# A change to a kernel

A Trainium2 kernel in raw Bass. Each change is traced through the code before it is run; then its result is given, and at the end why.

## The inputs

From the reference program:

~~~python
kernel_name = 'mk_xattn_ffn_d1_seqx_r2_7f987c'
~~~

The reference program's inputs, by name, type and shape:

~~~text
x: float32 [8, 512, 512]
ctx_1024: float32 [8, 77, 512]
_lenS2: int32 [8]
L0_xattn_Wq: float32 [512, 512]
L0_xattn_Wk: float32 [512, 512]
L0_xattn_Wv: float32 [512, 512]
L0_xattn_Wo: float32 [512, 512]
L0_ffn_gw1: float32 [128, 512]
L0_ffn_gb1: float32 [128]
L0_ffn_gw2: float32 [8, 128]
L0_ffn_gb2: float32 [8]
L0_ffn_qWm: float32 [512, 512]
L0_ffn_qU: float32 [8, 512, 16]
L0_ffn_qS: float32 [8, 16]
L0_ffn_qV: float32 [8, 16, 512]
L0_ffn_qb: float32 [512]
L0_ffn_kWm: float32 [512, 512]
L0_ffn_kU: float32 [8, 512, 16]
L0_ffn_kS: float32 [8, 16]
L0_ffn_kV: float32 [8, 16, 512]
L0_ffn_kb: float32 [512]
L0_ffn_vWm: float32 [512, 512]
L0_ffn_vU: float32 [8, 512, 16]
L0_ffn_vS: float32 [8, 16]
L0_ffn_vV: float32 [8, 16, 512]
L0_ffn_vb: float32 [512]
L0_ffn_oWm: float32 [512, 512]
L0_ffn_oU: float32 [8, 512, 16]
L0_ffn_oS: float32 [8, 16]
L0_ffn_oV: float32 [8, 16, 512]
L0_ffn_ob: float32 [512]
~~~

## The kernel

This version passes the check below. Parts that the changes do not touch are left out, as marked.

~~~python
from contextlib import ExitStack
import concourse.bass as bass
from concourse import mybir
ALU = mybir.AluOpType
ACT = mybir.ActivationFunctionType
AX = mybir.AxisListType
F32 = mybir.dt.float32
F32R = mybir.dt.float32r
I32 = mybir.dt.int32
U32 = mybir.dt.uint32
P = 128
B, S, D = 8, 512, 512
H, DH = 16, 32
NK = 77
NKP = NK + 1
E, R = 8, 16
DC = D // P
TT = S // P
HJ = H // DC
SCALE = float(DH) ** -0.5
MASKED = -1e20 * float(DH) ** 0.5
EPS = 1e-5
MASK_ROW, SHIFT_ROW = 3 * DH, 3 * DH + 1
# ... lines 24 to 73 stand in the diff
    if name == "load":
        n |= {"x_loaded": 16, "v1_loaded": 16}
    if name == "context":
        n |= {"v1_kept": 16 * B}
# ... lines 78 to 109 stand in the diff
        for key, k in increments(step).items():
            n[key] = n.get(key, 0) + k
    return n
class Count:
    def __init__(self, base, each=None, b=0):
        self.base, self.each, self.b, self.here = base, each or {}, b, {}
    def at(self, name, k=0):
        k += self.here.get(name, 0) + self.base.get(name, 0)
        return self.b * self.each[name] + k if self.each.get(name) else k
    def some(self, name, k=0):
        return self.at(name, k) >= 1 if not self.each else True
# ... lines 121 to 142 left out
def cross_and_mixture_attention(nc, x, ctxT, lens, Wq1, Wk1, Wv1, Wo1, gw1T, gb1, gw2T, gb2,
                                WmT, U, V, SV, qkb, vb, ob, ident, keypos, expert, rowcoef, out, v1_kept_hbm):
    ctx = ExitStack()
    with ctx:
        def sb(name, shape, dt=F32):
            return ctx.enter_context(nc.sbuf_tensor(name, shape, dt))
# ... lines 149 to 163 left out
        ones = sb("ones", [P, P])
# ... lines 165 to 168 left out
        x1 = sb("x1", [P, TT, D])
        kept = sb("kept", [P, TT, D])
        xhat = sb("xhat", [P, TT, D])
        XT = sb("XT", [P, DC, S])
# ... lines 173 to 175 left out
        Wvo = sb("Wvo", [P, DC, D])
        keys1 = sb("keys1", [P, DC, HJ, NKP], F32R)
        k1_hi = sb("k1_hi", [P, DC, NK], F32R)
# ... lines 179 to 185 stand in the diff
        probs = sb("probs", [P, 2 * HJ, S])
        inv_sum = sb("inv_sum", [P, S])
        negmax = sb("negmax", [P, P])
        shift = sb("shift", [HJ * TT, 2, P], F32R)
        bn = sb("bn", [P, TT, 6])
# ... lines 191 to 196 stand in the diff
        logits = sb("logits", [P, E])
        top = sb("top", [P, 8])
# ... lines 199 to 216 left out
        acc = bank("acc", 1)
        den = bank("den", 1)
        names = sorted({k for s in (PROLOGUE, BODY, EPILOGUE) for k in totals(s)})
        sems = {name: sem(name) for name in names}
# ... lines 221 to 223 left out
        consts_made = sem("consts_made")
        mask_step = sem("mask_step")
        def walk(engine, loop, handlers):
            pro, each = totals(PROLOGUE), totals(BODY)
            def segment(steps, count, before):
                banks = Banks(before)
                for step in steps:
                    if step[0] in handlers:
                        handlers[step[0]](count, step, banks)
                    elif bank_uses(step):
                        banks.last = (banks.last + bank_uses(step))[-2:]
                        banks.n += len(bank_uses(step))
                    count.advance(step)
            def row(n):
                return n
            c = Count({})
            c.row, c.ahead = None, row(0)
            segment(PROLOGUE, c, "")
            with loop(0, B - 1) as b:
                c = Count(pro, each, b)
                c.row, c.ahead = b, b + 1
                segment(BODY, c, "**")
            c = Count({k: pro.get(k, 0) + (B - 1) * each.get(k, 0) for k in {**pro, **each}})
            c.row, c.ahead = B - 1, None
            segment(EPILOGUE, c, "**")
# ... lines 249 to 252 left out
        def _(sp):
# ... lines 254 to 264 left out
                    sp.wait_ge(sems["pv_done"], c.at("pv_done"))
                sp.dma_start(x1[:], x[rows(c.ahead, 1)].rearrange("a (t p) d -> p (a t) d", p=P))\
                  .then_inc(sems["x_loaded"], 16)
                if c.row is not None:
                    sp.dma_start(V1[0:NK, :], v1_kept_hbm[rows(c.ahead, 1)].rearrange("a k d -> k (a d)"))\
                      .then_inc(sems["v1_loaded"], 16)
            def context(c, step, banks):
# ... lines 272 to 286 left out
                    sp.wait_ge(sems["dve_evacuated"], c.at("dve_evacuated", 2 * DC + b + 1))
                    sp.dma_start(v1_kept_hbm[b], xhat[0:NK, b % TT, :]).then_inc(sems["v1_kept"], 16)
                sp.wait_ge(sems["v1_kept"], 16 * B)
                sp.dma_start(V1[0:NK, :], v1_kept_hbm[0]).then_inc(sems["v1_loaded"], 16)
            def weff(c, step, banks):
                nxt = (step[1] + 1) % 4
                if step[1] == OP and c.ahead is None:
                    return
                for dc in range(DC):
# ... lines 296 to 301 stand in the diff
                    row = SHIFT_ROW + part
                    sp.dma_start(qs[row:row + 1, step[2] % 2, :, :].rearrange("p j (t n) -> p (j t) n", n=P)
                                 .bitcast(F32), shift[:, part, :].bitcast(F32))\
                      .then_inc(sems["shift_moved"], 16)
            def out2(c, step, banks):
                t = step[1]
# ... lines 308 to 314 stand in the diff
        def _(pool):
            for n, (what, value) in enumerate((
                    (ones[:], 1.0), (minus_half[:], -0.5), (negmax[:], 0.0),
                    (qs[MASK_ROW:MASK_ROW + 1, :, :, :].bitcast(F32), 1.0),
                    (ks[MASK_ROW:ROWS, :, :, :].bitcast(F32), 1.0),
                    (ks[MASK_ROW:MASK_ROW + 1, :, :, :].bitcast(F32), 0.0))):
# ... lines 321 to 327 stand in the diff
                    .then_inc(sems["rstd_ready"], 1)
            def residual(c, step, banks):
                pool.wait_ge(sems["dve_evacuated"], c.at("dve_evacuated"))
                if c.row is None:
                    pool.wait_ge(weights_loaded, 16 * 13)
                else:
                    pool.wait_ge(sems["out_stored"], c.at("out_stored"))
# ... lines 335 to 341 stand in the diff
            def xpose(c, step, banks):
                for t in range(TT):
                    p, _ = banks.next("A", c.at, {"A": 0, "D": 0})
                    act.wait_ge(sems["bank_full"], c.at("bank_full", t + 1))
                    nc.scalar.activation(XT[:, :, t * P:(t + 1) * P],
                                         pj[:, p, :].rearrange("p (c n) -> p c n", c=DC),
                                         ACT.Copy).then_inc(sems["act_evacuated"], 1)
            def exponentials(c, half, job, kt, done):
                keys = P if half == MIX else NK
                side = (kt if half == MIX else job) % 2
                read = kt - 1
                if c.some("pv_done", read):
                    act.wait_ge(sems["pv_done"], c.at("pv_done", read))
                for j in range(HJ):
# ... lines 356 to 366 stand in the diff
                for j in range(HJ):
                    src = pj[j * DH:(j + 1) * DH, p, :]
                    dst = stack[0:DH, slot, j, :]
                    if half == MIX:
                        ins = nc.scalar.activation(dst, src, ACT.Identity,
                                                   bias=qkb_sb[j * DH:(j + 1) * DH, w, job:job + 1])
# ... lines 373 to 387 stand in the diff
                    act.wait_ge(weights_loaded, 16 * 13)
                act.wait_ge(sems["bank_full"], c.at("bank_full", 1))
                nc.scalar.activation(hidden[:], pj[:, p, 0:1], ACT.Relu, bias=gb1_sb[:], scale=1.0 / S)\
                    .then_inc(sems["act_evacuated"], 1)
# ... lines 392 to 405 stand in the diff
            for b in range(B):
                nc.vector.tensor_scalar(valid[:, b, :], keypos_sb[:], lens_f[:, b:b + 1], None, ALU.is_lt)\
                    .then_inc(mask_step, 1)
            dve.wait_ge(mask_step, B + 1)
# ... lines 410 to 413 left out
            def context(c, step, banks):
# ... lines 415 to 419 left out
                        dve.wait_ge(sems["bank_full"], n)
# ... lines 421 to 424 left out
                            .then_inc(sems["dve_evacuated"], 1)
# ... lines 426 to 428 left out
                    dve.wait_ge(sems["bank_full"], n)
# ... lines 430 to 432 left out
                        .then_inc(sems["dve_evacuated"], 1)
            def keys1_stack(c, step, banks):
# ... lines 435 to 440 left out
                    dve.wait_ge(sems["dve_evacuated"], c.at("dve_evacuated"))
                else:
                    dve.wait_ge(sems["pv_done"], c.at("pv_done", -1))
# ... lines 444 to 456 left out
                for j in range(HJ):
                    then(nc.vector.tensor_copy(keys1[DH:2 * DH, :, j, 0:NK],
                                               k1_lo[j * DH:(j + 1) * DH].bitcast(F32)))
                for half in range(3):
                    a, b = ((0, 2), (2, 3), (3, 4))[half]
# ... lines 462 to 478 stand in the diff
                dve.wait_ge(sems["bank_full"], c.at("bank_full"))
                if c.row is None and step[0] == "ln1":
                    dve.wait_ge(sems["v1_kept"], 16 * B)
# ... lines 482 to 509 stand in the diff
                for j in range(HJ):
                    dve.wait_ge(sems["hi_done"], c.at("hi_done", j + 1))
# ... lines 512 to 516 left out
                        .then_inc(sems["dve_evacuated" if j == HJ - 1 else "lo_step"], 1)
            def shift_parts(c, step, banks):
                p, _ = banks.next("D", c.at, {"A": 0, "D": 0})
                dve.wait_ge(sems["bank_full"], c.at("bank_full", 1))
                if c.some("shift_moved"):
                    dve.wait_ge(sems["shift_moved"], c.at("shift_moved"))
                nc.vector.tensor_copy(shift[:, 0, :], pj[0:HJ * TT, p, 0:P]).then_inc(sems["shift_hi"], 1)
# ... lines 524 to 542 stand in the diff
                    .then_inc(sems["vs_ready"], 1)
            def weff(c, step, banks):
# ... lines 545 to 548 left out
                for dc in range(DC):
                    b, _ = banks.next("D", c.at, {"A": 0, "D": 0})
                    dve.wait_ge(sems[f"wm_loaded{dc}"], c.at(f"wm_loaded{dc}", 16))
                    dve.wait_ge(sems["bank_full"], c.at("bank_full", dc + 1))
                    nc.vector.tensor_tensor(dst[:, dc, :], pj[:, b, :], wm_ring[:, dc, :], ALU.add)\
                        .then_inc(sems["dve_evacuated"], 1)
# ... lines 555 to 561 stand in the diff
            def out1(c, step, banks):
                for t in range(TT):
                    p, _ = banks.next("D", c.at, {"A": 0, "D": 0})
# ... lines 565 to 570 stand in the diff
                dve.wait_ge(sems["residual_kept"], c.at("residual_kept"))
                dve.wait_ge(sems["bank_full"], c.at("bank_full", 1))
# ... lines 573 to 580 stand in the diff
                nc.vector.tensor_scalar(hiddenB[:], ones[:], hidden[:, 0:1], None, ALU.mult)\
                    .then_inc(sems["gate_step"], 1)
            def gate_top(c, step, banks):
                p, _ = banks.next("D", c.at, {"A": 0, "D": 0})
# ... lines 585 to 588 left out
                    ins.then_inc(sems["gate_step"], 1)
                    wait = settle if n == 1 else dve.wait_ge
                    wait(sems["gate_step"], c.at("gate_step", n))
                dve.wait_ge(sems["bank_full"], c.at("bank_full", 1))
                nc.vector.tensor_tensor(logits[:], pj[:, p, 0:E], gb2_sb[:], ALU.add)\
                    .then_inc(sems["dve_evacuated"], 1)
                settle(sems["dve_evacuated"], c.at("dve_evacuated", 1))
# ... lines 596 to 604 left out
                step_done(nc.vector.tensor_tensor(g[:, 7:9], sel[:], g[:, 5:7], ALU.mult))
                step_done(nc.vector.tensor_tensor(g[:, 9:10], g[:, 7:8], g[:, 8:9], ALU.add))
# ... lines 607 to 614 stand in the diff
            pe.wait_ge(consts_loaded, 64)
            pe.wait_ge(consts_made, 6)
# ... lines 617 to 621 left out
            def context(c, step, banks):
# ... lines 623 to 631 left out
                        mm.then_inc(sems["bank_full"], 1)
                for b in range(B):
                    p = take(c, banks, "D", used)
                    for dc in range(DC):
                        mm = nc.tensor.matmul(pj[0:NK, p, :], ctxT_sb[:, dc, b * NK:(b + 1) * NK],
                                              Wv1_sb[:, dc, :], start=(dc == 0), stop=(dc == DC - 1))
                    mm.then_inc(sems["bank_full"], 1)
            def xpose(c, step, banks):
                used = {"A": 0, "D": 0}
                for t in range(TT):
                    p = take(c, banks, "A", used)
                    pe.wait_ge(sems["xhat_ready"], c.at("xhat_ready", t + 1 - TT))
                    for dc in range(DC):
# ... lines 645 to 665 stand in the diff
                    else:
                        for j in range(HJ):
                            mm = nc.tensor.matmul(sc[:, n % 2, j * NKP:(j + 1) * NKP],
                                                  qs[0:MASK_ROW + 1, slot, j, n * P:(n + 1) * P],
                                                  keys1[0:MASK_ROW + 1, job, j, :], start=True, stop=True)
                        mm.then_inc(sems["scores_full"], 1)
            def scores_transposed(c, half, job, kt, j, done):
                slot = job % 2
                if kt == 0 and j == 0:
                    pe.wait_ge(sems["shift_moved"], c.at("shift_moved"))
                if c.some("exp_done", done - 1):
                    pe.wait_ge(sems["exp_done"], c.at("exp_done", done - 1))
                keys = P if half == MIX else NK
                lhsT = (ks[0:ROWS, slot, j, kt * P:(kt + 1) * P] if half == MIX
# ... lines 680 to 748 stand in the diff
                pe.wait_ge(sems["vs_ready"], c.at("vs_ready"))
                for dc in range(DC):
                    b = take(c, banks, "D", used)
                    nc.tensor.matmul(pj[:, b, :], vs[:, p % 2, dc * P:(dc + 1) * P], U_sb[:, p, :],
                                     start=True, stop=True).then_inc(sems["bank_full"], 1)
            def vproj(c, step, banks):
                used = {"A": 0, "D": 0}
                pe.wait_ge(sems["act_evacuated"], c.at("act_evacuated"))
                pe.wait_ge(sems["dve_evacuated"], c.at("dve_evacuated"))
                for t in range(TT):
                    p = take(c, banks, "D", used)
                    for dc in range(DC):
# ... lines 761 to 767 stand in the diff
                for dc in range(DC):
                    mm = nc.tensor.matmul(pj[:, p, :], srcT[:, dc, t * P:(t + 1) * P], W[:, dc, :],
                                          start=(dc == 0), stop=(dc == DC - 1))
                mm.then_inc(sems["bank_full"], 1)
            def out1(c, step, banks):
                used = {"A": 0, "D": 0}
                pe.wait_ge(sems["normed"], c.at("normed"))
# ... lines 775 to 782 stand in the diff
                pe.wait_ge(sems["gate_step"], c.at("gate_step"))
                for dc in range(DC):
                    mm = nc.tensor.matmul(pj[:, p, 0:1], gw1T_sb[:, dc, :], pooled[:, dc:dc + 1],
                                          start=(dc == 0), stop=(dc == DC - 1))
                mm.then_inc(sems["bank_full"], 1)
            def gate_top(c, step, banks):
                p = take(c, banks, "D", {"A": 0, "D": 0})
# ... lines 790 to 797 stand in the diff
    import numpy as np
    import concourse.bacc as bacc
    from concourse.bass_utils import run_bass_kernel_spmd
    w = {k.removeprefix("L0_ffn_"): np.asarray(v) for k, v in ffn.items()}
    at = np.arange(P)
# ... lines 803 to 833 left out
~~~

## The check

Each version is built for the chip and then run in the instruction-level simulator with its race detector on. The run must end, and the outputs must be finite and agree with the reference within bounds. A version can fail by a data race, a semaphore race, a deadlock, NaN or inf, wrong values, a read of memory that it has not written, or a refusal by the build. The simulator fills memory that was never written with NaN and refuses most reads of bytes that still belong to an earlier tile.

## Change 1, to the kernel above

~~~diff
--- before.py
+++ after.py
@@ -24,50 +24,44 @@
 ROWS = SHIFT_ROW + 2
 QP, KP, VP, OP = range(4)
 CROSS, MIX = 0, 1
+def mix_cycle(job, then, project):
+    return ([("attend", MIX, job, then), ("shift", *then), project[0], ("finish", MIX, job)] + project[1:])
+def cross_cycles():
+    steps = []
+    for job in range(DC):
+        steps.append(("attend", CROSS, job, None))
+        if job + 2 < DC:
+            steps.append(("proj", CROSS, job + 2, 0, None))
+        if job + 1 < DC:
+            steps += [("scores", CROSS, job + 1), ("shift", CROSS, job + 1), ("finish", CROSS, job)]
+    return steps
+MIX_START = [("weff", QP), ("weff", KP), ("proj", MIX, 0, 0, None), ("proj", MIX, 0, 1, None), ("load",),
+             ("weff", VP), ("vproj", (MIX, 0)), ("shift", MIX, 0), ("proj", MIX, 1, 0, None), ("ln1",),
+             ("proj", MIX, 1, 1, (MIX, 0)),
+             *mix_cycle(0, (MIX, 1), [("proj", MIX, 2, 0, None), ("proj", MIX, 2, 1, (MIX, 1))]),
+             *mix_cycle(1, (MIX, 2), [("proj", MIX, 3, 0, None), ("proj", MIX, 3, 1, (MIX, 2))])]
+SECOND_HALF = [("out1",), ("ln2",), ("out2", 1), ("xpose",), ("pooled",), ("out2", 2),
+               ("gate_hidden",), ("gate_top",), ("out2", 3), ("residual",)]
+PROLOGUE = ([("load",), ("context",), ("ln1",), ("keys1",), ("xpose",), ("proj", CROSS, 0, 0, None),
+             ("proj", CROSS, 1, 0, None), ("scores", CROSS, 0), ("shift", CROSS, 0)] + cross_cycles()
+            + [("finish", CROSS, 3)] + [step for step in SECOND_HALF if step[0] != "out2"])
+BODY = (MIX_START
+        + mix_cycle(2, (MIX, 3), [("xpose",), ("proj", CROSS, 0, 0, (MIX, 3)), ("keys1",)])
+        + mix_cycle(3, (CROSS, 0), [("proj", CROSS, 1, 0, None)])
+        + cross_cycles() + [("finish", CROSS, 3), ("weff", OP), ("out2", 0)] + SECOND_HALF)
+EPILOGUE = ([step for step in MIX_START if step[0] not in ("load", "ln1")]
+            + mix_cycle(2, (MIX, 3), [("weff", OP), ("first", MIX, 3)])
+            + [("attend", MIX, 3, None), ("finish", MIX, 3)] + [("out2", t) for t in range(TT)])
+BANK_USES = {"context": "D" * (2 * DC + B), "xpose": "A" * TT, "weff": "D" * DC, "vproj": "D" * TT,
+             "shift": "D", "out1": "D" * TT, "out2": "D", "gate_hidden": "A", "gate_top": "D", "proj": "D"}
 def score_tiles(half):
     return TT if half == CROSS else TT * HJ
-def scores_fill(half, job):
-    return ("scores", half, job, 0, score_tiles(half)) if half is not None else None
-def between(half, job, after):
-    steps = [("shift", half, job), ("norm",)]
-    if after is not None and after[0] == MIX:
-        steps += [("proj", *after, 0, None), ("proj", *after, 1, ("scoresT", half, job) if half == MIX else None)]
-    elif after is not None:
-        steps += [("proj", *after, 0, None)]
-    return steps
-def attend(half, job, then):
-    early = half == MIX and 1 <= job <= 2
-    return [("attend", half, job, early, scores_fill(*then))]
-CROSS_START = [("proj", CROSS, 0, 0, None), ("proj", CROSS, 1, 0, None),
-               ("only", scores_fill(CROSS, 0)), ("shift", CROSS, 0)]
-CROSS_REST = [
-    *attend(CROSS, 0, (CROSS, 1)), *between(CROSS, 1, (CROSS, 2)),
-    *attend(CROSS, 1, (CROSS, 2)), *between(CROSS, 2, (CROSS, 3)),
-    *attend(CROSS, 2, (CROSS, 3)), ("shift", CROSS, 3), ("norm",)]
-MIX_START = [("weff", QP), ("weff", KP), ("proj", MIX, 0, 0, None), ("proj", MIX, 0, 1, None), ("weff", VP),
-             ("vproj", ("scores", MIX, 0, 0, 12)), ("proj", MIX, 1, 0, ("scores", MIX, 0, 12, 16)),
-             ("shift", MIX, 0), ("proj", MIX, 1, 1, None),
-             *attend(MIX, 0, (MIX, 1)), *between(MIX, 1, (MIX, 2))]
-PROLOGUE = ([("load",), ("context",), ("ln1",), ("keys1",), ("xpose",)] + CROSS_START + CROSS_REST
-            + attend(CROSS, 3, (None, None))
-            + [("norm",), ("out1",), ("ln2",), ("xpose",), ("pooled",), ("gate_hidden",), ("gate_top",),
-               ("residual",)])
-BODY = (MIX_START + [("load",)]
-        + attend(MIX, 1, (MIX, 2)) + between(MIX, 2, (MIX, 3)) + [("ln1",), ("keys1",)]
-        + attend(MIX, 2, (MIX, 3)) + [("shift", MIX, 3), ("norm",), ("xpose",), ("proj", CROSS, 0, 0, None)]
-        + attend(MIX, 3, (CROSS, 0)) + [("shift", CROSS, 0), ("norm",), ("proj", CROSS, 1, 0, None)]
-        + CROSS_REST + [("weff", OP)] + attend(CROSS, 3, (None, None))
-        + [("norm",), ("out2", 0), ("out1",), ("ln2",), ("out2", 1), ("xpose",), ("pooled",), ("out2", 2),
-           ("gate_hidden",), ("gate_top",), ("out2", 3), ("residual",)])
-EPILOGUE = (MIX_START + attend(MIX, 1, (MIX, 2)) + between(MIX, 2, (MIX, 3)) + attend(MIX, 2, (MIX, 3))
-            + [("shift", MIX, 3), ("norm",), ("weff", OP)] + attend(MIX, 3, (None, None)) + [("norm",)]
-            + [("out2", t) for t in range(TT)])
-BANK_USES = {"context": "D" * (2 * DC + B), "xpose": "A" * TT, "weff": "D" * DC, "vproj": "D" * TT,
-             "shift": "D", "out1": "D" * TT, "out2": "D", "gate_hidden": "A", "gate_top": "D"}
+def scores_within(step):
+    return {"scores": step[1:], "vproj": step[-1], "attend": step[-1]}.get(step[0])
+def early_within(step):
+    return step[4] if step[0] == "proj" else step[1:] if step[0] == "first" else None
 def bank_uses(step):
-    return "D" if step[0] == "proj" else BANK_USES.get(step[0], "")
-def fill_of(step):
-    return step[-1] if isinstance(step[-1], tuple) else None
+    return BANK_USES.get(step[0], "")
 def increments(step):
     name, uses = step[0], bank_uses(step)
     n = {"bank_full": len(uses), "act_evacuated": uses.count("A"), "dve_evacuated": uses.count("D")}
@@ -78,32 +72,40 @@
     if name == "keys1":
         n |= {"keys1_step": 6 + 2 * HJ}
     if name in ("ln1", "ln2"):
-        n |= {"ln_step": 2 * TT + 1, "rstd_ready": 1, "xhat_ready": TT}
+        n |= {"ln_step": TT + 1 + TT * (name == "ln1"), "rstd_ready": 1, "xhat_ready": TT}
+    if name == "out1":
+        n |= {"ln_step": TT}
     if name == "proj":
-        n |= {"hi_done": HJ, "dup_done": 1, "lo_step": HJ - 1}
-    if name == "norm":
-        n |= {"sum_inverted": 1, "normed": 1}
-    fill = fill_of(step)
-    if fill and fill[0] == "scores":
-        n |= {"scores_full": fill[4] - fill[3], "rowmax_done": fill[4] - fill[3]}
-    if fill and fill[0] == "scoresT":
+        slot = step[2] % 2
+        n |= {"hi_done": HJ, "lo_step": HJ - 1}
+        n |= {f"q_dup{slot}": 16} if step[3] == 0 else {f"k_dup{slot}_01": 16, f"k_dup{slot}_23": 16}
+    if scores_within(step):
+        tiles = score_tiles(scores_within(step)[0])
+        n |= {"scores_full": tiles, "rowmax_done": tiles}
+    if early_within(step):
         n |= {"scoresT_full": HJ, "exp_done": HJ}
     if name == "shift":
         n |= {"shift_hi": 1, "shift_moved": 32}
     if name == "attend":
-        keys = S // P if step[1] == MIX else 1
-        n |= {"scoresT_full": HJ * (keys - step[3]), "exp_done": HJ * (keys - step[3]), "pv_done": keys}
+        keys, done = (TT - 1, TT - 1) if step[1] == MIX else (1, 0)
+        n |= {"scoresT_full": HJ * keys, "exp_done": HJ * keys, "pv_done": done}
+    if name == "finish":
+        n |= {"pv_done": 1, "copied": 2, "sum_inverted": 1, "normed": 1}
     if name == "weff":
         n |= {f"wm_loaded{dc}": 16 for dc in range(DC)} | {"vs_ready": int(step[1] != OP)}
     if name == "gate_top":
         n |= {"vs_ready": 1, "gate_step": 11, "gate_exp": 1}
-    if name in ("gate_hidden", "pooled"):
+    if name == "gate_hidden":
         n |= {"gate_step": 1}
+    if name == "pooled":
+        n |= {"gate_step": TT + 1}
     if name == "residual":
         n |= {"residual_kept": TT}
     if name == "out2":
         n |= {"out_stored": 16}
     return n
+def scores_by(place):
+    return -(-TT * HJ * place // (TT * (DC - 1)))
 def totals(steps):
     n = {}
     for step in steps:
@@ -179,7 +181,7 @@
         k1_lo = sb("k1_lo", [P, DC, NK], F32R)
         V1 = sb("V1", [P, D])
         V2 = sb("V2", [P, TT, D])
-        ctx1T = sb("ctx1T", [P, DC, S])
+        ctx1T = xhat
         ctx2T = sb("ctx2T", [P, DC, S])
         qs = sb("qs", [P, 2, HJ, S], F32R)
         ks = sb("ks", [P, 2, HJ, S], F32R)
@@ -191,6 +193,7 @@
         meanvar = sb("meanvar", [P, TT, 2])
         vareps = sb("vareps", [P, TT])
         rstd = sb("rstd", [P, TT])
+        tile_sums = sb("tile_sums", [P, DC, TT])
         pooled = sb("pooled", [P, DC])
         hidden = sb("hidden", [P, 1])
         hiddenB = sb("hiddenB", [P, P])
@@ -296,6 +299,19 @@
                     sp.wait_ge(sems["dve_evacuated"], c.at("dve_evacuated", dc + 1))
                     sp.dma_start(wm_ring[:, dc, :], WmT[nxt, dc * P:(dc + 1) * P, :])\
                       .then_inc(sems[f"wm_loaded{dc}"], 16)
+            def duplicate(c, step, banks):
+                _, half, job, w, _ = step
+                slot = job % 2
+                if w == 0:
+                    sp.wait_ge(sems["hi_done"], c.at("hi_done", HJ))
+                    sp.dma_start(qs[DH:2 * DH, slot, :, :].bitcast(F32), qs[0:DH, slot, :, :].bitcast(F32))\
+                      .then_inc(sems[f"q_dup{slot}"], 16)
+                    return
+                for j in (0, 2):
+                    sp.wait_ge(sems["hi_done"], c.at("hi_done", j + 2))
+                    sp.dma_start(ks[2 * DH:3 * DH, slot, j:j + 2, :].bitcast(F32),
+                                 ks[0:DH, slot, j:j + 2, :].bitcast(F32))\
+                      .then_inc(sems[f"k_dup{slot}_{j}{j + 1}"], 16)
             def move_shift(c, step, banks):
                 sp.wait_ge(sems["dve_evacuated"], c.at("dve_evacuated", 1))
                 for part in range(2):
@@ -308,7 +324,7 @@
                 sp.wait_ge(sems["dve_evacuated"], c.at("dve_evacuated", 1))
                 sp.dma_start(out[rows(c.row, 1), t * P:(t + 1) * P, :].rearrange("a p d -> p (a d)"),
                              kept[:, t, :]).then_inc(sems["out_stored"], 16)
-            walk(sp, sp.Fori, {"load": load, "context": context, "weff": weff, "shift": move_shift,
+            walk(sp, sp.Fori, {"load": load, "context": context, "weff": weff, "proj": duplicate, "shift": move_shift,
                                "out2": out2})
             sp.wait_ge(sems["out_stored"], 16 * B * TT)
         @block.gpsimd
@@ -321,7 +337,7 @@
                 nc.gpsimd.memset(what, value).then_inc(consts_made, 1)
                 pool.wait_ge(consts_made, n + 1)
             def inverse_deviation(c, step, banks):
-                pool.wait_ge(sems["ln_step"], c.at("ln_step", 2 * TT + 1))
+                pool.wait_ge(sems["ln_step"], c.at("ln_step", TT + 1 + TT * (step[0] == "ln1")))
                 if c.row is not None or step[0] == "ln2":
                     pool.wait_ge(sems["xhat_ready"], c.at("xhat_ready"))
                 nc.gpsimd.tensor_tensor(rstd[:], vareps[:], minus_half[:], ALU.pow)\
@@ -335,7 +351,13 @@
                 for t in range(TT):
                     nc.gpsimd.tensor_tensor(kept[:, t, :], x1[:, t, :], ob_sb[:], ALU.add)\
                         .then_inc(sems["residual_kept"], 1)
-            walk(pool, pool.Fori, {"ln1": inverse_deviation, "ln2": inverse_deviation,
+            def divide(c, step, banks):
+                _, half, job = step
+                out_ = (ctx1T, ctx2T)[half][:, job, :]
+                pool.wait_ge(sems["copied"], c.at("copied", 2))
+                pool.wait_ge(sems["sum_inverted"], c.at("sum_inverted", 1))
+                nc.gpsimd.tensor_tensor(out_, out_, inv_sum[:], ALU.mult).then_inc(sems["normed"], 1)
+            walk(pool, pool.Fori, {"finish": divide, "ln1": inverse_deviation, "ln2": inverse_deviation,
                                    "residual": residual})
         @block.scalar
         def _(act):
@@ -356,11 +378,13 @@
                     act.wait_ge(sems["scoresT_full"], c.at("scoresT_full", done + j + 1))
                     nc.scalar.activation(probs[0:keys, side * HJ + j, :], scT[0:keys, j % 2, :],
                                          ACT.Exp, scale=SCALE).then_inc(sems["exp_done"], 1)
+            def first(c, step, banks):
+                exponentials(c, *early_within(step), 0, 0)
             def proj(c, step, banks):
-                _, half, job, w, fill = step
+                _, half, job, w, early = step
                 slot = job % 2
-                if fill and fill[0] == "scoresT":
-                    exponentials(c, fill[1], fill[2], 0, 0)
+                if early:
+                    first(c, step, banks)
                 stack = (qs, ks)[w]
                 p, _ = banks.next("D", c.at, {"A": 0, "D": 0})
                 act.wait_ge(sems["bank_full"], c.at("bank_full", 1))
@@ -373,15 +397,18 @@
                     else:
                         ins = nc.scalar.activation(dst, src, ACT.Copy)
                     ins.then_inc(sems["hi_done"], 1)
-                act.wait_ge(sems["hi_done"], c.at("hi_done", HJ))
-                at = (DH, 2 * DH)[w]
-                nc.scalar.activation(stack[at:at + DH, slot, :, :],
-                                     stack[0:DH, slot, :, :].bitcast(F32), ACT.Copy)\
-                    .then_inc(sems["dup_done"], 1)
             def attend(c, step, banks):
-                _, half, job, early, _ = step
-                for kt in range(int(early), TT if half == MIX else 1):
-                    exponentials(c, half, job, kt, HJ * (kt - early))
+                _, half, job, _ = step
+                for kt in range(1, TT) if half == MIX else (0,):
+                    exponentials(c, half, job, kt, HJ * (kt - 1) if half == MIX else 0)
+            def finish(c, step, banks):
+                _, half, job = step
+                act.wait_ge(sems["pv_done"], c.at("pv_done", 1))
+                if c.some("normed"):
+                    act.wait_ge(sems["normed"], c.at("normed"))
+                nc.scalar.activation(inv_sum[:], den[:, 0, :], ACT.Copy).then_inc(sems["copied"], 1)
+                nc.scalar.activation((ctx1T, ctx2T)[half][:, job, :], acc[:, 0, :], ACT.Copy)\
+                    .then_inc(sems["copied"], 1)
             def gate_hidden(c, step, banks):
                 p, _ = banks.next("A", c.at, {"A": 0, "D": 0})
                 if c.row is None:
@@ -392,14 +419,14 @@
             def gate_top(c, step, banks):
                 act.wait_ge(sems["gate_step"], c.at("gate_step", 4))
                 nc.scalar.activation(g[:, 1:2], g[:, 0:1], ACT.Exp).then_inc(sems["gate_exp"], 1)
-            walk(act, act.Fori, {"xpose": xpose, "proj": proj, "attend": attend,
+            walk(act, act.Fori, {"xpose": xpose, "proj": proj, "first": first, "attend": attend,
+                                 "finish": finish,
                                  "gate_hidden": gate_hidden, "gate_top": gate_top})
         @block.vector
         def _(dve):
             def settle(semaphore, value):
                 dve.wait_ge(semaphore, value)
                 nc.vector.memset(carrier[:], 0.0)
-            last_attended = None
             dve.wait_ge(consts_loaded, 64)
             nc.vector.tensor_copy(lens_f[:], lens_i[:]).then_inc(mask_step, 1)
             dve.wait_ge(mask_step, 1)
@@ -462,17 +489,15 @@
                     then(nc.vector.tensor_copy(keys1[2 * DH:3 * DH, a:b, :, 0:NK],
                                                keys1[0:DH, a:b, :, 0:NK].bitcast(F32)))
             def layernorm(c, step, banks):
-                for t in range(TT):
-                    if step[0] == "ln1":
-                        if t == 0:
-                            dve.wait_ge(sems["x_loaded"], c.at("x_loaded"))
-                    else:
-                        dve.wait_ge(sems["dve_evacuated"], c.at("dve_evacuated", t + 1 - TT))
+                new = TT if step[0] == "ln1" else 0
+                if new:
+                    dve.wait_ge(sems["x_loaded"], c.at("x_loaded"))
+                for t in range(new):
                     nc.vector.bn_stats(bn[:, t, :], x1[:, t, :]).then_inc(sems["ln_step"], 1)
-                settle(sems["ln_step"], c.at("ln_step", TT))
+                settle(sems["ln_step"], c.at("ln_step", new))
                 for t in range(TT):
                     nc.vector.bn_aggr(meanvar[:, t, :], bn[:, t, :]).then_inc(sems["ln_step"], 1)
-                dve.wait_ge(sems["ln_step"], c.at("ln_step", 2 * TT))
+                dve.wait_ge(sems["ln_step"], c.at("ln_step", new + TT))
                 nc.vector.tensor_scalar(vareps[:], meanvar[:, :, 1], EPS, None, ALU.add)\
                     .then_inc(sems["ln_step"], 1)
                 dve.wait_ge(sems["rstd_ready"], c.at("rstd_ready", 1))
@@ -482,28 +507,24 @@
                 for t in range(TT):
                     nc.vector.tensor_scalar(xhat[:, t, :], x1[:, t, :], meanvar[:, t, 0:1], rstd[:, t:t + 1],
                                             ALU.subtract, ALU.mult).then_inc(sems["xhat_ready"], 1)
-            def reduce_scores(c, fill, first, end):
-                _, half, job, n0, _ = fill
-                for n in range(n0 + first, n0 + end):
-                    dve.wait_ge(sems["scores_full"], c.at("scores_full", n - n0 + 1))
-                    if half == MIX:
+            def reduce_scores(c, step, first, end):
+                for n in range(first, end):
+                    dve.wait_ge(sems["scores_full"], c.at("scores_full", n + 1))
+                    if scores_within(step)[0] == MIX:
                         out_, in_ = negmax[:, n:n + 1], sc[:, n % 2, :]
                     else:
                         out_ = negmax[:, n:HJ * TT:TT]
                         in_ = sc[:, n % 2, 0:HJ * NKP].rearrange("p (j k) -> p j k", j=HJ)
                     nc.vector.tensor_reduce(out_, in_, AX.X, ALU.max, negate=True)\
                         .then_inc(sems["rowmax_done"], 1)
-            def reduce_all(c, step):
-                fill = fill_of(step)
-                if fill and fill[0] == "scores":
-                    reduce_scores(c, fill, 0, fill[4] - fill[3])
-            def only(c, step, banks):
-                dve.wait_ge(consts_made, 6)
-                reduce_all(c, step)
+            def row_maxima(c, step, banks):
+                if scores_within(step):
+                    if c.row is None:
+                        dve.wait_ge(consts_made, 6)
+                    reduce_scores(c, step, 0, score_tiles(scores_within(step)[0]))
             def proj(c, step, banks):
-                _, half, job, w, fill = step
+                _, half, job, w, _ = step
                 slot = job % 2
-                reduce_all(c, step)
                 stack = (qs, ks)[w]
                 p, _ = banks.next("D", c.at, {"A": 0, "D": 0})
                 at = (2 * DH, DH)[w]
@@ -524,19 +545,9 @@
                 dve.wait_ge(sems["shift_hi"], c.at("shift_hi", 1))
                 nc.vector.tensor_tensor(shift[:, 1, :], pj[0:HJ * TT, p, 0:P], shift[:, 0, :].bitcast(F32),
                                         ALU.subtract).then_inc(sems["dve_evacuated"], 1)
-            def attend(c, step, banks):
-                nonlocal last_attended
-                last_attended = step[1], step[2]
-                reduce_all(c, step)
-            def norm(c, step, banks):
-                half, job = last_attended
-                dve.wait_ge(sems["pv_done"], c.at("pv_done"))
-                if c.some("normed"):
-                    dve.wait_ge(sems["normed"], c.at("normed"))
-                nc.vector.reciprocal(inv_sum[:], den[:, 0, :]).then_inc(sems["sum_inverted"], 1)
-                dve.wait_ge(sems["sum_inverted"], c.at("sum_inverted", 1))
-                nc.vector.tensor_tensor((ctx1T, ctx2T)[half][:, job, :], acc[:, 0, :], inv_sum[:], ALU.mult)\
-                    .then_inc(sems["normed"], 1)
+            def invert(c, step, banks):
+                dve.wait_ge(sems["copied"], c.at("copied", 1))
+                nc.vector.reciprocal(inv_sum[:], inv_sum[:]).then_inc(sems["sum_inverted"], 1)
             def scale_v(c, p, k):
                 dve.wait_ge(sems["bank_full"], c.at("bank_full", k))
                 nc.vector.tensor_scalar(vs[:, p % 2, :], V_sb[:, p, :], g[:, 10 + p:11 + p], None, ALU.mult)\
@@ -555,7 +566,7 @@
             def vproj(c, step, banks):
                 for t in range(TT):
                     p, _ = banks.next("D", c.at, {"A": 0, "D": 0})
-                    reduce_scores(c, step[1], 3 * t, 3 * t + 3)
+                    reduce_scores(c, step, scores_by((DC - 1) * t), scores_by((DC - 1) * (t + 1)))
                     dve.wait_ge(sems["bank_full"], c.at("bank_full", t + 1))
                     nc.vector.tensor_tensor(V2[:, t, :], pj[:, p, :], vb_sb[:], ALU.add)\
                         .then_inc(sems["dve_evacuated"], 1)
@@ -565,6 +576,8 @@
                     dve.wait_ge(sems["bank_full"], c.at("bank_full", t + 1))
                     nc.vector.tensor_tensor(x1[:, t, :], pj[:, p, :], x1[:, t, :], ALU.add)\
                         .then_inc(sems["dve_evacuated"], 1)
+                    dve.wait_ge(sems["dve_evacuated"], c.at("dve_evacuated", t + 1))
+                    nc.vector.bn_stats(bn[:, t, :], x1[:, t, :]).then_inc(sems["ln_step"], 1)
             def out2(c, step, banks):
                 t = step[1]
                 p, _ = banks.next("D", c.at, {"A": 0, "D": 0})
@@ -573,8 +586,12 @@
                 nc.vector.tensor_tensor(kept[:, t, :], pj[:, p, :], kept[:, t, :], ALU.add)\
                     .then_inc(sems["dve_evacuated"], 1)
             def pool_tokens(c, step, banks):
-                dve.wait_ge(sems["act_evacuated"], c.at("act_evacuated"))
-                nc.vector.tensor_reduce(pooled[:], XT[:], AX.X, ALU.add).then_inc(sems["gate_step"], 1)
+                for t in range(TT):
+                    dve.wait_ge(sems["act_evacuated"], c.at("act_evacuated", t + 1 - TT))
+                    nc.vector.tensor_reduce(tile_sums[:, :, t:t + 1], XT[:, :, t * P:(t + 1) * P], AX.X,
+                                            ALU.add).then_inc(sems["gate_step"], 1)
+                dve.wait_ge(sems["gate_step"], c.at("gate_step", TT))
+                nc.vector.tensor_reduce(pooled[:], tile_sums[:], AX.X, ALU.add).then_inc(sems["gate_step"], 1)
             def gate_hidden(c, step, banks):
                 banks.next("A", c.at, {"A": 0, "D": 0})
                 dve.wait_ge(sems["act_evacuated"], c.at("act_evacuated", 1))
@@ -607,8 +624,9 @@
                 step_done(nc.vector.tensor_scalar(g[:, 10:14], SV_sb[:], g[:, 9:10], None, ALU.mult))
                 scale_v(c, QP, 0)
             walk(dve, dve.Fori, {"context": context, "keys1": keys1_stack, "ln1": layernorm,
-                                 "ln2": layernorm, "proj": proj, "only": only, "shift": shift_parts,
-                                 "attend": attend, "norm": norm, "pooled": pool_tokens, "weff": weff, "vproj": vproj, "out1": out1,
+                                 "ln2": layernorm, "proj": proj, "scores": row_maxima,
+                                 "shift": shift_parts, "attend": row_maxima, "finish": invert,
+                                 "pooled": pool_tokens, "weff": weff, "vproj": vproj, "out1": out1,
                                  "out2": out2, "gate_hidden": gate_hidden, "gate_top": gate_top})
         @block.tensor
         def _(pe):
@@ -645,21 +663,30 @@
                         mm = nc.tensor.transpose(pj[:, p, dc * P:(dc + 1) * P], xhat[:, t, dc * P:(dc + 1) * P],
                                                  ident_sb[:])
                     mm.then_inc(sems["bank_full"], 1)
-            def stacks_ready(c, half):
-                pe.wait_ge(sems["dve_evacuated"], c.at("dve_evacuated"))
-                pe.wait_ge(sems["dup_done"], c.at("dup_done"))
+            stacked = {}
+            def stacks_ready(c, half, job):
+                slot = job % 2
+                pe.wait_ge(sems["dve_evacuated"],
+                           c.at("dve_evacuated", stacked[half, job] - c.here.get("dve_evacuated", 0)))
+                pe.wait_ge(sems[f"q_dup{slot}"], c.at(f"q_dup{slot}"))
                 if half == CROSS:
                     pe.wait_ge(sems["keys1_step"], c.at("keys1_step"))
-            def scores(c, fill, first, end):
-                _, half, job, n0, n1 = fill
+                    if c.row is None:
+                        pe.wait_ge(mask_step, B + 3)
+                else:
+                    pe.wait_ge(sems[f"k_dup{slot}_01"], c.at(f"k_dup{slot}_01"))
+            def scores(c, step, first, end):
+                half, job = scores_within(step)
                 slot = job % 2
-                if first == 0:
-                    stacks_ready(c, half)
-                for n in range(n0 + first, min(n0 + end, n1)):
-                    if c.some("rowmax_done", n - n0 - 1):
-                        pe.wait_ge(sems["rowmax_done"], c.at("rowmax_done", n - n0 - 1))
+                for n in range(first, end):
+                    if n == 0:
+                        stacks_ready(c, half, job)
+                    if c.some("rowmax_done", n - 1):
+                        pe.wait_ge(sems["rowmax_done"], c.at("rowmax_done", n - 1))
                     if half == MIX:
                         j, t = n // TT, n % TT
+                        if n == 2 * TT:
+                            pe.wait_ge(sems[f"k_dup{slot}_23"], c.at(f"k_dup{slot}_23"))
                         nc.tensor.matmul(sc[:, n % 2, :], qs[0:3 * DH, slot, j, t * P:(t + 1) * P],
                                          ks[0:3 * DH, slot, j, :], start=True, stop=True)\
                             .then_inc(sems["scores_full"], 1)
@@ -680,69 +707,89 @@
                         else keys1[0:ROWS, job, j, 0:NK])
                 nc.tensor.matmul(scT[0:keys, j % 2, :], lhsT, qs[0:ROWS, slot, j, :],
                                  start=True, stop=True).then_inc(sems["scoresT_full"], 1)
-            def only(c, step, banks):
-                pe.wait_ge(mask_step, B + 3)
-                scores(c, step[1], 0, score_tiles(step[1][1]))
+            def scores_alone(c, step, banks):
+                scores(c, step, 0, score_tiles(step[1]))
+            def first(c, step, banks):
+                for j in range(HJ):
+                    scores_transposed(c, *early_within(step), 0, j, j)
             def proj(c, step, banks):
-                _, half, job, w, fill = step
+                _, half, job, w, early = step
                 if c.row is None:
                     pe.wait_ge(weights_loaded, 16 * 13)
                 pe.wait_ge(sems["act_evacuated"], c.at("act_evacuated"))
                 if half == MIX and job == 0:
                     pe.wait_ge(sems["dve_evacuated"], c.at("dve_evacuated", 0 if w == 0 else -1))
+                stacked[half, job] = c.here.get("dve_evacuated", 0) + 1
                 p = take(c, banks, "D", {"A": 0, "D": 0})
                 W = Wq1_sb if half == CROSS else Wqk[:, w]
                 for dc in range(DC):
                     mm = nc.tensor.matmul(pj[:, p, :], W[:, dc, job * P:(job + 1) * P], XT[:, dc, :],
                                           start=(dc == 0), stop=(dc == DC - 1))
-                    if dc == DC - 1:
-                        mm.then_inc(sems["bank_full"], 1)
-                    if fill and fill[0] == "scores":
-                        scores(c, fill, dc, dc + 1)
-                    if fill and fill[0] == "scoresT":
-                        scores_transposed(c, fill[1], fill[2], 0, dc, dc)
+                    if early and dc in (1, 2):
+                        scores_transposed(c, *early, 0, dc - 1, dc - 1)
+                mm.then_inc(sems["bank_full"], 1)
+                if early:
+                    for j in (2, 3):
+                        scores_transposed(c, *early, 0, j, j)
             def turn_shift(c, step, banks):
                 p = take(c, banks, "D", {"A": 0, "D": 0})
                 pe.wait_ge(sems["rowmax_done"], c.at("rowmax_done"))
                 nc.tensor.transpose(pj[:, p, 0:P], negmax[:], ident_sb[:]).then_inc(sems["bank_full"], 1)
-            def p_times_v(c, half, job, kt, exps):
+            def p_times_v(half, job, kt, to):
                 keys, key_tiles = (P, TT) if half == MIX else (NK, 1)
                 side = (kt if half == MIX else job) % 2
-                pe.wait_ge(sems["exp_done"], c.at("exp_done", exps))
-                if kt == 0:
-                    if c.some("normed"):
-                        pe.wait_ge(sems["normed"], c.at("normed"))
-                    if half == CROSS:
-                        pe.wait_ge(sems["v1_loaded"], c.at("v1_loaded"))
+                for j in range(HJ):
+                    head = (job * HJ + j) * DH
+                    lhsT = (ones[0:keys, 0:DH] if to is den else
+                            V2[:, kt, head:head + DH] if half == MIX else V1[0:NK, head:head + DH])
+                    mm = nc.tensor.matmul(to[j * DH:(j + 1) * DH, 0, :], lhsT,
+                                          probs[0:keys, side * HJ + j, :],
+                                          start=(kt == 0), stop=(kt == key_tiles - 1))
+                if to is den:
+                    mm.then_inc(sems["pv_done"], 1)
+            def attend(c, step, banks):
+                _, half, job, then = step
+                if half == CROSS:
+                    for j in range(HJ):
+                        scores_transposed(c, half, job, 0, j, j)
+                    return
+                tiles = score_tiles(then[0]) if then else 0
+                per_key_tile, skipped = 6, 5
+                places = per_key_tile * (TT - 1) - skipped
+                filled, place = 0, 0
+                def scores_between():
+                    nonlocal filled, place
+                    place += 1
+                    until = max(0, -(-tiles * (place - skipped) // places))
+                    if until > filled:
+                        scores(c, step, filled, until)
+                        filled = until
+                for kt in range(1, TT):
+                    done = HJ * (kt - 1)
+                    scores_transposed(c, half, job, kt, 0, done)
+                    scores_between()
+                    scores_transposed(c, half, job, kt, 1, done + 1)
+                    scores_between()
+                    pe.wait_ge(sems["exp_done"], c.at("exp_done", done))
+                    if kt == 1:
+                        pe.wait_ge(sems["copied"], c.at("copied"))
+                    p_times_v(half, job, kt - 1, acc)
+                    scores_between()
+                    scores_transposed(c, half, job, kt, 2, done + 2)
+                    scores_between()
+                    scores_transposed(c, half, job, kt, 3, done + 3)
+                    scores_between()
+                    p_times_v(half, job, kt - 1, den)
+                    scores_between()
+            def finish(c, step, banks):
+                _, half, job = step
+                pe.wait_ge(sems["exp_done"], c.at("exp_done"))
+                if half == CROSS:
+                    pe.wait_ge(sems["v1_loaded"], c.at("v1_loaded"))
+                    if c.some("copied"):
+                        pe.wait_ge(sems["copied"], c.at("copied"))
                 for to in (acc, den):
-                    for j in range(HJ):
-                        head = (job * HJ + j) * DH
-                        lhsT = (ones[0:keys, 0:DH] if to is den else
-                                V2[:, kt, head:head + DH] if half == MIX else V1[0:NK, head:head + DH])
-                        mm = nc.tensor.matmul(to[j * DH:(j + 1) * DH, 0, :], lhsT,
-                                              probs[0:keys, side * HJ + j, :],
-                                              start=(kt == 0), stop=(kt == key_tiles - 1))
-                mm.then_inc(sems["pv_done"], 1)
-            def attend(c, step, banks):
-                _, half, job, early, fill = step
-                key_tiles = TT if half == MIX else 1
-                tiles = score_tiles(fill[1]) if fill else 0
-                filled = 0
-                def take_fill(until):
-                    nonlocal filled
-                    if fill and until > filled:
-                        scores(c, fill, filled, until)
-                        filled = until
-                for kt in range(key_tiles + 1):
-                    for half_of_heads in range(2):
-                        if early <= kt < key_tiles:
-                            for j in (2 * half_of_heads, 2 * half_of_heads + 1):
-                                scores_transposed(c, half, job, kt, j, HJ * (kt - early) + j)
-                        if kt or not early:
-                            part = 2 * kt + half_of_heads + 1
-                            take_fill(min(tiles, -(-tiles * part // (2 * key_tiles))))
-                    if kt:
-                        p_times_v(c, half, job, kt - 1, HJ * (kt - early))
+                    p_times_v(half, job, TT - 1 if half == MIX else 0, to)
             def weff(c, step, banks):
                 p = step[1]
                 used = {"A": 0, "D": 0}
@@ -761,7 +808,8 @@
                         mm = nc.tensor.matmul(pj[:, p, :], XT[:, dc, t * P:(t + 1) * P], Wvo[:, dc, :],
                                               start=(dc == 0), stop=(dc == DC - 1))
                         if dc < DC - 1:
-                            scores(c, step[1], 3 * t + dc, 3 * t + dc + 1)
+                            place = (DC - 1) * t + dc
+                            scores(c, step, scores_by(place), scores_by(place + 1))
                     mm.then_inc(sems["bank_full"], 1)
             def project_out(c, banks, used, srcT, W, t):
                 p = take(c, banks, "D", used)
@@ -775,8 +823,9 @@
                 for t in range(TT):
                     project_out(c, banks, used, ctx1T, Wo1_sb, t)
             def out2(c, step, banks):
-                pe.wait_ge(sems["normed"], c.at("normed"))
-                pe.wait_ge(sems["dve_evacuated"], c.at("dve_evacuated"))
+                pe.wait_ge(sems["normed"], c.at("normed", -DC if c.ahead is not None else 0))
+                if step[1] == 0:
+                    pe.wait_ge(sems["dve_evacuated"], c.at("dve_evacuated"))
                 project_out(c, banks, {"A": 0, "D": 0}, ctx2T, Wvo, step[1])
             def gate_hidden(c, step, banks):
                 p = take(c, banks, "A", {"A": 0, "D": 0})
@@ -790,8 +839,8 @@
                 pe.wait_ge(sems["gate_step"], c.at("gate_step"))
                 nc.tensor.matmul(pj[:, p, 0:E], hiddenB[:], gw2T_sb[:], start=True, stop=True)\
                     .then_inc(sems["bank_full"], 1)
-            walk(pe, pe.Fori, {"context": context, "xpose": xpose, "proj": proj, "only": only,
-                               "shift": turn_shift, "attend": attend, "weff": weff, "vproj": vproj,
+            walk(pe, pe.Fori, {"context": context, "xpose": xpose, "proj": proj, "scores": scores_alone,
+                               "shift": turn_shift, "first": first, "attend": attend, "finish": finish, "weff": weff, "vproj": vproj,
                                "out1": out1, "out2": out2, "gate_hidden": gate_hidden,
                                "gate_top": gate_top})
 def kernel(x, ctx_1024, _lenS2, L0_xattn_Wq, L0_xattn_Wk, L0_xattn_Wv, L0_xattn_Wo, **ffn):
~~~

### Trace

Step 1. The hunks, in order.
- Schedule tables: new `mix_cycle`, `cross_cycles`, `SECOND_HALF`, and a rewritten `MIX_START`. `load` and `ln1` move earlier, `norm` becomes `finish`, and `scores` and `first` are new steps.
- `increments`: new `q_dup*`, `k_dup*`, `copied`. The counts of `ln_step`, `pv_done`, `gate_step` and `exp_done` change.
- Buffers: `ctx1T = xhat`; new `tile_sums`.
- SP: `duplicate` copies the hi rows of `qs` and `ks` by DMA.
- Pool: `divide`, and a new `ln_step` target.
- ACT: `first` and `finish`; the duplicate copy is gone.
- DVE: `layernorm`, `row_maxima`, `invert`, `out1` with `bn_stats`, `pool_tokens` per tile.
- PE: `stacks_ready`, `scores`, `proj`, `attend`, `finish`, `out2`.

Step 2. Does `ctx1T = xhat` lose live data? Both are [128,4,512] F32. In BODY `ln1` writes xhat, then `xpose` in `mix_cycle(2)` reads it. The first CROSS `finish` comes after `mix_cycle(3)`. ACT writes ctx1T there, and ACT itself waited for `bank_full` of all four transposes in `xpose`. Then `out1` reads ctx1T after `normed`. `ln2` overwrites xhat after `dve.wait_ge(sems["bank_full"], c.at("bank_full"))`, which counts the out1 matmuls. The next `ln1` uses the same wait, which covers the second xpose. In the prologue the V1 staging in xhat is covered by `v1_kept`. Every reuse has an order.

Step 3. The normalisation chain. ACT waits `pv_done` +1 and earlier `normed`, copies den to inv_sum (`copied` 1), then acc to ctx (`copied` 2). DVE waits 1 and inverts in place. Pool waits `copied` 2 and `sum_inverted` 1, multiplies and raises `normed`. Pool touches SBUF only, as the Trainium skill's PSUM page requires. The next ACT write of inv_sum waits for `normed`. PE restarts acc at `kt == 1` after `c.at("copied")`, or in CROSS `finish` after the same. No bank is written under a reader.

Step 4. Duplicate DMAs. `proj(MIX,2,0)` writes slot 0 after `attend(MIX,0)`. Its hi writes wait for `bank_full`, and the Trainium skill's TensorE page says matmuls complete in program order, so the slot-0 readers are finished. `qs[DH:2*DH]` is issued after `hi_done` HJ; ks halves after j+2. PE waits `q_dup{slot}` and `k_dup{slot}_01` at n = 0, and `_23` at n = 2*TT = 8, head 2. Can two DMAs fill one semaphore together? The next DMA of that slot needs a later proj, which PE issues after its wait on the former. Each semaphore has one transfer in flight. SP moves 32 partitions to 32 others with dim 0 first, which is legal.

Step 5. `stacks_ready` uses `stacked[half, job] - c.here...`. `at` adds `here` back, leaving base + stacked, the end of that job's last proj. CROSS 0 is projected in BODY's `mix_cycle(2)` and scored in `mix_cycle(3)`, the same segment. The key never crosses a segment stale.

Step 6. This wait is weaker than before; is V2 still ordered? In `attend(MIX,0)`, `p_times_v(..., 0, acc)` runs after place 2, before scores start (place 6 gives ceil(16/13) = 2). So `stacks_ready` does not cover it. But exp_done for kt 0 follows scoresT, which waited `shift_moved`. SP issued that after DVE's shift `dve_evacuated`, counted after all four vproj evacuations. V2 is ready by that chain.

Step 7. Score fills. places = 6*3-5 = 13; place runs to 18, so until = ceil(16*13/13) = 16, and 4 for CROSS. In vproj `scores_by` gives 0, 2, 3, 4 within t = 0 and 16 at place 12. DVE takes 4 per t. `rowmax_done` n-1 leaves one tile in the other bank; tile totals of 4 and 16 keep parity. Counts agree.

Step 8. Probs. CROSS 0 uses side 0 and waits `pv_done` -1, through MIX 3 kt 2, the last side-0 reader. CROSS 1 uses side 1, waiting through finish MIX 3. Early MIX kt 0 uses side 0 and leaves only the latest finish outstanding, which is side 1. kt 1 waits for all earlier, kt 2 for +1 and kt 3 for +2, matching den of kt 0 and 1. `pv_done` is 3 in attend plus 1 in finish. Reuse is closed.

Step 9. Can PE and ACT block each other? In an early proj, PE emits j 0 and 1 between matmuls, raises `bank_full`, then j 2 waits one exp. ACT does four exps first, then waits `bank_full`, which is already issued. In attend kt 1, scoresT j 2 waits for exp 0 of kt 1, which needs only earlier `pv_done`. At kt 2 ACT needs den of kt 0, issued at the end of PE's kt 1. In CROSS, exps need only earlier `pv_done`. No cycle appears.

Step 10. LayerNorm counts. ln1: 4 stats, 4 aggregates, 1 epsilon = 9; Pool waits 9. out1 adds 4; ln2 then adds 5 and Pool waits 5. `bn_stats` in out1 waits `dve_evacuated` t+1 before reading x1, the same-engine wait that the Trainium skill's VectorE page demands. `settle` at `new = 0` covers all four.

Step 11. pool_tokens: waits `act_evacuated` t+1-TT per tile, writes `tile_sums[:, :, t:t+1]`, 4 increments, then waits TT and reduces; total 5 = TT+1. All columns are written before the read. The output [128,4,1] has 4 elements as the reduction gives.

Step 12. `load` moved: `pv_done` c.at covers V1's last CROSS reader, now in the previous row. The wait protecting x1 against `residual` would stand in lines 254 to 264, left out; the handler is unchanged and both old and new places follow residual. keys1 waits `pv_done` -1, after the last CROSS scores; its new place still precedes the CROSS 0 scores, and `keys1_step` is waited.

Step 13. out2: `normed` minus DC leaves out exactly the four CROSS divisions, since Pool runs MIX 0 to 3 first. Wvo from `weff(OP)` is covered by the `dve_evacuated` wait at t = 0. In EPILOGUE the offset is 0. out1 waits for all.

Step 14. Build: no use of `only`, `fill_of` or `dup_done` remains in the diff's lines; `first` has handlers on ACT and PE, and counts match. SBUF shrinks by 8 KiB and grows by 64 bytes per partition.

Step 15. No fault emerged. The riskiest new access is the shared xhat/ctx1T, closed by `dve.wait_ge(sems["bank_full"], c.at("bank_full"))`; next is V2 under the relaxed `stacks_ready`, closed by `shift_moved`. The remaining doubt is the unseen load wait and bank helper. The forecast is that the version passes.

Verdict before the run: it passes the check (chance of passing: 80 in 100).

### Result

The version passed the check.

## Why change 1 passed

A near version deadlocked:

~~~text
DeadlockException: Deadlock detected!
simulate(): machine quiescent with 16 timeline(s) still parked — deadlock:
  Core 0: DVE waits for PE, PE waits for DVE.
  The program has branches, so an instruction said to be still to come may never run.
  Core 0: DVE is stuck at I-1825 (TensorReduce, kernel.py:519): scores_full (Sem124) is 21 and must be >= 22. PE I-3450 (Matmult, kernel.py:691) adds 1 on each pass of its loop, and PE is stuck in that loop at I-3476; 137 more instructions would add to it.
  Core 0: PE is stuck at I-3476 (Matmult, kernel.py:691): rowmax_done (Sem121) is 20 and must be >= 21. DVE I-1805 (TensorReduce, kernel.py:51
~~~

From that version to this one:

~~~diff
--- before.py
+++ after.py
@@ -106,6 +106,5 @@
     return n
 def scores_by(place):
-    places = TT * DC - 1
-    return min(TT * HJ, -(-TT * HJ * place // places))
+    return -(-TT * HJ * place // (TT * (DC - 1)))
 def totals(steps):
     n = {}
@@ -568,5 +567,5 @@
                 for t in range(TT):
                     p, _ = banks.next("D", c.at, {"A": 0, "D": 0})
-                    reduce_scores(c, step, scores_by(TT * t), scores_by(TT * t + DC - 1))
+                    reduce_scores(c, step, scores_by((DC - 1) * t), scores_by((DC - 1) * (t + 1)))
                     dve.wait_ge(sems["bank_full"], c.at("bank_full", t + 1))
                     nc.vector.tensor_tensor(V2[:, t, :], pj[:, p, :], vb_sb[:], ALU.add)\
@@ -810,5 +809,6 @@
                                               start=(dc == 0), stop=(dc == DC - 1))
                         if dc < DC - 1:
-                            scores(c, step, scores_by(TT * t + dc), scores_by(TT * t + dc + 1))
+                            place = (DC - 1) * t + dc
+                            scores(c, step, scores_by(place), scores_by(place + 1))
                     mm.then_inc(sems["bank_full"], 1)
             def project_out(c, banks, used, srcT, W, t):
~~~

The most fragile place is `vproj`, where 16 MIX score tiles are shared out over four token tiles, by PE in three places each and by DVE in one batch each. Waits count by tile number: DVE waits `c.at("scores_full", n + 1)`, PE waits `c.at("rowmax_done", n - 1)`. So the ranges must be contiguous.

The passing line is `-(-TT * HJ * place // (TT * (DC - 1)))` with `place = (DC - 1) * t + dc`. At places 0 to 3 it gives 0, 2, 3, 4, and at place 12 it gives 16. DVE's `scores_by((DC - 1) * t)` gives 0, 4, 8, 12, 16, so no tile is missed.

The near version stepped `TT * t + dc` over 15 places. For t = 0 it ended at place 3, value 4; t = 1 began at place 4, value 5. Tile 4 was never issued, and tiles 8 and 12 would go the same way. The prologue's four CROSS jobs leave both semaphores at 16. PE issues tiles 0 to 3 and 5, so `scores_full` is 21. DVE at n = 5 needs 22. PE at n = 6 needs `rowmax_done` 21 and finds 20. Those are the message's numbers. The deciding rule comes from the code: waits indexed by tile need every tile issued.

On a chip. No chip run of this version is shown, and a pass in the simulator leaves that open.

The trace in hindsight. The forecast was right. Step 7 decided it: "0, 2, 3, 4 within t = 0 and 16 at place 12", with DVE taking 4 per t, recounts correctly and is the very property the near version lacked. Step 6's chain for V2 through `shift_moved` also holds in the printed code. Step 12 rested on left-out lines for the wait that protects x1, and step 15 left the bank helper open; the pass settles both for the simulator.

To carry over. When two engines split numbered tiles over places with a rounding formula, evaluate it at both sides of each outer-loop boundary and check that one range ends where the next begins, because waits indexed by tile number hang on a skipped tile.
